# Ordering of the GpSimd residual writes at the hand-over between scan directions

A Trainium2 kernel in raw Bass, reviewed for correctness before it was run.

## The reference

~~~python
import numpy as np
import jax
import jax.numpy as jnp
def _softmax(x, axis=-1):
    return jax.nn.softmax(x, axis=axis)
def _gelu(x):
    return jax.nn.gelu(x, approximate=True)
def _silu(x):
    return jax.nn.silu(x)
def _sigmoid(x):
    return jax.nn.sigmoid(x)
def _layernorm(x, axis=-1, eps=1e-5):
    m = jnp.mean(x, axis=axis, keepdims=True)
    v = jnp.var(x, axis=axis, keepdims=True)
    return (x - m) / jnp.sqrt(v + eps)
def _scatter_add(tgt, idx, src, axis=0):
    return tgt.at[idx].add(src)
def _segment_sum(src, seg, n):
    return jax.ops.segment_sum(src, seg, n)
kernel_name = 'mk_conv_preact_d2_conv_nchw48_2c24cf'
def setup_inputs(seed: int = 0):
    np.random.seed(seed)
    _w = jnp.asarray
    def _rec_inputs():
        import jax
        import jax.numpy as jnp
        _gk = jax.random.key(seed)
        x = -0.0002221 + 1 * jax.random.normal(jax.random.fold_in(_gk, 1), (2, 48, 512, 512), jnp.float32)
        return x
    x = _rec_inputs()
    def _L0_conv_setup():
        import jax, jax.numpy as jnp
        import numpy as np
        from jax import lax
        DIM = 48
        HEADS = 8
        NBLK = 4
        DN = ('NCHW', 'OIHW', 'NCHW')
        EPS = 1e-12
        def _to_blocks(t, b, heads, c, h1, w1, N):
            t = t.reshape(b, heads, c, h1, N, w1, N)
            t = t.transpose(0, 1, 2, 4, 6, 3, 5)
            return t.reshape(b, heads, c * N * N, h1 * w1)
        def _from_blocks(t, b, heads, c, h1, w1, N):
            t = t.reshape(b, heads, c, N, N, h1, w1)
            t = t.transpose(0, 1, 2, 5, 3, 6, 4)
            return t.reshape(b, heads * c, h1 * N, w1 * N)
        key = jax.random.key(seed)
        ks = jax.random.split(key, 5)
        return {'x': jax.random.normal(ks[0], (2, DIM, 512, 512), dtype=jnp.float32), 'qkv_w': jax.random.normal(ks[1], (3 * DIM, DIM, 1, 1), dtype=jnp.float32) * 0.05, 'dw_w': jax.random.normal(ks[2], (3 * DIM, 1, 3, 3), dtype=jnp.float32) * 0.05, 'proj_w': jax.random.normal(ks[3], (DIM, DIM, 1, 1), dtype=jnp.float32) * 0.05, 'temperature': jnp.ones((HEADS, 1, 1), dtype=jnp.float32)}
    _L0_conv_all = _L0_conv_setup()
    _L0_conv_in = {k: v for k, v in _L0_conv_all.items() if k in ('qkv_w', 'dw_w', 'proj_w', 'temperature', )}
    del _L0_conv_all
    def _L1_conv_setup():
        import jax, jax.numpy as jnp
        import numpy as np
        B, C, H, W = (32, 48, 64, 128)
        K = 5
        def _conv1d(x, w, b):
            y = jax.lax.conv_general_dilated(x, w, window_strides=(1,), padding=[(2, 2)], dimension_numbers=('NCH', 'OIH', 'NCH'))
            return y + b[None, :, None]
        key = jax.random.key(seed)
        ks = jax.random.split(key, 7)
        s = 0.02
        return {'x': jax.random.normal(ks[0], (B, C, H, W), dtype=jnp.float32), 'down_w': jax.random.normal(ks[1], (C, C, K), dtype=jnp.float32) * s, 'down_b': jax.random.normal(ks[2], (C,), dtype=jnp.float32) * s, 'right_w': jax.random.normal(ks[3], (C, C, K), dtype=jnp.float32) * s, 'right_b': jax.random.normal(ks[4], (C,), dtype=jnp.float32) * s, 'left_w': jax.random.normal(ks[5], (C, C, K), dtype=jnp.float32) * s, 'left_b': jax.random.normal(ks[6], (C,), dtype=jnp.float32) * s}
    _L1_conv_all = _L1_conv_setup()
    _L1_conv_in = {k: v for k, v in _L1_conv_all.items() if k in ('down_w', 'down_b', 'right_w', 'right_b', 'left_w', 'left_b', )}
    del _L1_conv_all
    return {
        "x": x,
        "L0_conv_qkv_w": _L0_conv_in["qkv_w"],
        "L0_conv_dw_w": _L0_conv_in["dw_w"],
        "L0_conv_proj_w": _L0_conv_in["proj_w"],
        "L0_conv_temperature": _L0_conv_in["temperature"],
        "L1_conv_down_w": _L1_conv_in["down_w"],
        "L1_conv_down_b": _L1_conv_in["down_b"],
        "L1_conv_right_w": _L1_conv_in["right_w"],
        "L1_conv_right_b": _L1_conv_in["right_b"],
        "L1_conv_left_w": _L1_conv_in["left_w"],
        "L1_conv_left_b": _L1_conv_in["left_b"],
    }
def reference(x, L0_conv_qkv_w, L0_conv_dw_w, L0_conv_proj_w, L0_conv_temperature, L1_conv_down_w, L1_conv_down_b, L1_conv_right_w, L1_conv_right_b, L1_conv_left_w, L1_conv_left_b):
    import jax
    import jax.numpy as jnp
    def _L0_conv_ref(x, qkv_w, dw_w, proj_w, temperature):
        import jax, jax.numpy as jnp
        import numpy as np
        from jax import lax
        DIM = 48
        HEADS = 8
        NBLK = 4
        DN = ('NCHW', 'OIHW', 'NCHW')
        EPS = 1e-12
        def _to_blocks(t, b, heads, c, h1, w1, N):
            t = t.reshape(b, heads, c, h1, N, w1, N)
            t = t.transpose(0, 1, 2, 4, 6, 3, 5)
            return t.reshape(b, heads, c * N * N, h1 * w1)
        def _from_blocks(t, b, heads, c, h1, w1, N):
            t = t.reshape(b, heads, c, N, N, h1, w1)
            t = t.transpose(0, 1, 2, 5, 3, 6, 4)
            return t.reshape(b, heads * c, h1 * N, w1 * N)
        b, _, h, w = x.shape
        N = NBLK
        h_pad = -h % N
        w_pad = -w % N
        if h_pad or w_pad:
            x = jnp.pad(x, ((0, 0), (0, 0), (0, h_pad), (0, w_pad)), mode='reflect')
        h_after, w_after = (h + h_pad, w + w_pad)
        h1, w1 = (h_after // N, w_after // N)
        qkv = lax.conv_general_dilated(x, qkv_w, (1, 1), 'VALID', dimension_numbers=DN)
        qkv = lax.conv_general_dilated(qkv, dw_w, (1, 1), ((1, 1), (1, 1)), dimension_numbers=DN, feature_group_count=3 * DIM)
        q, k, v = jnp.split(qkv, 3, axis=1)
        c = DIM // HEADS
        q = _to_blocks(q, b, HEADS, c, h1, w1, N)
        k = _to_blocks(k, b, HEADS, c, h1, w1, N)
        v = _to_blocks(v, b, HEADS, c, h1, w1, N)
        q = q / jnp.maximum(jnp.linalg.norm(q, axis=-1, keepdims=True), EPS)
        k = k / jnp.maximum(jnp.linalg.norm(k, axis=-1, keepdims=True), EPS)
        attn = jnp.einsum('bhcn,bhdn->bhcd', q, k) * temperature
        attn = jax.nn.softmax(attn, axis=-1)
        out = jnp.einsum('bhcd,bhdn->bhcn', attn, v)
        out = _from_blocks(out, b, HEADS, c, h1, w1, N)
        out = lax.conv_general_dilated(out, proj_w, (1, 1), 'VALID', dimension_numbers=DN)
        return out[:, :, :h, :w]
    def _L1_conv_ref(x, down_w, down_b, right_w, right_b, left_w, left_b):
        import jax, jax.numpy as jnp
        import numpy as np
        B, C, H, W = (32, 48, 64, 128)
        K = 5
        def _conv1d(x, w, b):
            y = jax.lax.conv_general_dilated(x, w, window_strides=(1,), padding=[(2, 2)], dimension_numbers=('NCH', 'OIH', 'NCH'))
            return y + b[None, :, None]
        Bb, Cc, Hh, Ww = x.shape
        def step(w, b):
            def f(carry, inp):
                nxt = inp + _conv1d(carry, w, b)
                return (nxt, nxt)
            return f
        xs = jnp.moveaxis(x, 2, 0)
        d0 = xs[0]
        _, d_rest = jax.lax.scan(step(down_w, down_b), d0, xs[1:])
        D = jnp.concatenate([d0[None], d_rest], 0)
        seq = jnp.concatenate([D[Hh - 3::-1], D[Hh - 1:Hh]], 0)
        u0 = D[Hh - 1]
        _, u_rest = jax.lax.scan(step(down_w, down_b), u0, seq)
        U = jnp.concatenate([u0[None], u_rest], 0)[::-1]
        ws = jnp.moveaxis(jnp.moveaxis(U, 0, 2), 3, 0)
        r0 = ws[0]
        _, r_rest = jax.lax.scan(step(right_w, right_b), r0, ws[1:])
        R = jnp.concatenate([r0[None], r_rest], 0)
        l0 = R[Ww - 1]
        _, l_rest = jax.lax.scan(step(left_w, left_b), l0, R[Ww - 2::-1])
        L = jnp.concatenate([l0[None], l_rest], 0)[::-1]
        return jnp.moveaxis(L, 0, 3)
    def _gn(v, G=16, eps=1e-5):
        B_, C_, H_, W_ = v.shape
        g = v.reshape(B_, G, C_ // G, H_, W_)
        m = jnp.mean(g, axis=(2, 3, 4), keepdims=True)
        s = jnp.var(g, axis=(2, 3, 4), keepdims=True)
        return ((g - m) / jnp.sqrt(s + eps)).reshape(v.shape)
    def _ln_c(v, eps=1e-6):
        m = jnp.mean(v, axis=1, keepdims=True)
        s = jnp.var(v, axis=1, keepdims=True)
        return (v - m) / jnp.sqrt(s + eps)
    def _ln_t(v, eps=1e-5):
        m = jnp.mean(v, axis=-1, keepdims=True)
        s = jnp.var(v, axis=-1, keepdims=True)
        return (v - m) / jnp.sqrt(s + eps)
    def _to_tokens(v):
        B_, C_, H_, W_ = v.shape
        return v.reshape(B_, C_, H_ * W_).transpose(0, 2, 1)
    def _from_tokens(t, like):
        B_, C_, H_, W_ = like.shape
        return t.transpose(0, 2, 1).reshape(B_, C_, H_, W_)
    x = x + _L0_conv_ref(_gn(x), L0_conv_qkv_w, L0_conv_dw_w, L0_conv_proj_w, L0_conv_temperature)
    x = x + _L1_conv_ref(_gn(x), L1_conv_down_w, L1_conv_down_b, L1_conv_right_w, L1_conv_right_b, L1_conv_left_w, L1_conv_left_b)
    return x
_drawn_inputs = setup_inputs
def setup_inputs(seed=0):
    import zlib
    import numpy as np
    out = dict(_drawn_inputs(seed))
    spreads = {'L0_conv_temperature': (1.0, 0.6)}
    factors = {'L0_conv_qkv_w': 8.0,
     'L0_conv_dw_w': 8.0,
     'L0_conv_proj_w': 8.0,
     'L1_conv_right_b': 4.413,
     'L1_conv_left_b': 3.663,
     'L1_conv_down_b': 3.069}
    for name, (base, spread) in spreads.items():
        noise = np.random.default_rng([zlib.crc32(name.encode()), seed]).standard_normal(out[name].shape)
        drawn = base * np.exp(spread * noise) if base else spread * noise
        out[name] = jnp.asarray(drawn.astype(out[name].dtype))
    for name, factor in factors.items():
        out[name] = (out[name] * factor).astype(out[name].dtype)
    return out
~~~

## The kernel before

This version failed with a data race:

~~~text
RaceCondition: Single-core race (core 0)
WRITE(lo) without proper synchronization with prior op WRITE(lo) which is Pool instruction #1049, but this WRITE is only synchronized with Pool instructions through #1048.
Prior Instruction I-16266 :  PL TensorTensor wait:S[state_done0]>=R[Pool_tmp_16262] out=[dt.float32r@lo_set+1:[[516, 112], [1, 256]]] in=[dt.float32@lines1_set+15872:[[16384, 112], [1, 256]], dt.float32r@hi_set+259:[[1032, 112], [1, 256]]] op=AluOpType.subtract  update:S[lo_ready0]++1
Current Instruction I-16285 :  PL TensorTensor wait:S[state_done0]>=R[Pool_tmp_16281] out=[dt.float32r@lo_set+1:[[516, 112], [1, 256]]] in=[dt.float32@ring_set+3584:[[4096, 112], [1, 256]], dt.float32r@hi_set+1:[[1032, 112], [1, 256]]] op=AluOpType.subtract  update:S[lo_ready0]++1
~~~

Parts that the change does not touch are left out, as marked.

~~~python
from contextlib import ExitStack
import concourse.bass as bass
from concourse import mybir
F32 = mybir.dt.float32
F32R = mybir.dt.float32r
ALU = mybir.AluOpType
ACT = mybir.ActivationFunctionType
AX = mybir.AxisListType
B, C, H, W = 2, 48, 512, 512
HEADS = 8
HC = C // HEADS
N = 4
TOK = W // N
HD = HC * N * N
ODD = 64
PP = ODD + C
T = 16
G = H // T
NP = T // 2
NB = T // N
W2 = W // 2
K = 5
GN_EPS = 1e-5
WAYS = ("down", "up", "right", "left")
GROUP = C // 16
def flat(ap):
    return ap.rearrange("p a b -> p (a b)")
def program(nc, x, wqkv, dwqkv, projT, temp, down_w, down_b, right_w, right_b, left_w, left_b,
            gstat, gsel, g112, ident, out):
    def dram(name, shape):
        return nc.dram_tensor(name, shape, F32).ap()
# ... lines 32 to 37 left out
    with ExitStack() as whole:
        def sem(name):
            return whole.enter_context(nc.semaphore(name))
        def keep(name, shape, dt=F32):
            return whole.enter_context(nc.sbuf_tensor(name, shape, dt))
        x1_stats = keep("x1_stats", [PP, B, G * NP, 6])
        g112_sb = keep("g112_sb", [PP, PP])
        with ExitStack() as before_scan:
            def until_scan(name, shape, dt=F32):
                return before_scan.enter_context(nc.sbuf_tensor(name, shape, dt))
# ... lines 48 to 69 left out
def setup_and_stats(nc, sem, x, wqkv, dwqkv, gstat, gsel, g112, ident, tap_high, tap_low, edge_high, edge_low,
                    mean0, negmean0, g112_sb, eye):
    CH, FM = 8192, 512
    BC = 128
    NCH = B * C * H * W // BC // CH
    PER = CH // FM
    QKV = 3 * C
    xv = x.rearrange("b c h w -> (b c h w)").rearrange("(p n f) -> p n f", p=BC, f=CH)
    with ExitStack() as ctx:
        def sb(name, shape):
            return ctx.enter_context(nc.sbuf_tensor(name, shape, F32))
# ... lines 81 to 94 left out
        ps_mean = ctx.enter_context(nc.psum_tensor("ps_mean", [BC, 512], F32))
        ps_sel = ctx.enter_context(nc.psum_tensor("ps_sel", [128, 512], F32))
# ... lines 97 to 102 left out
        NPARAM = 4 + 2 * 5 + 8 + 12
# ... lines 104 to 184 left out
def attention(nc, sem, x, tap_high, tap_low, edge_high, edge_low, mean0, negmean0, temp, eye, v_blocks, attT):
    HQ = 2 * HEADS
    QKV = 3 * C
    NT = NB * G
    CASTS = N + 2
    EDGE = 64
    with ExitStack() as ctx:
        def sb(name, shape, dt=F32):
            return ctx.enter_context(nc.sbuf_tensor(name, shape, dt))
# ... lines 194 to 196 left out
        with ExitStack() as inner:
            def sbi(name, shape, dt=F32):
                return inner.enter_context(nc.sbuf_tensor(name, shape, dt))
            def psum(name, shape):
                return inner.enter_context(nc.psum_tensor(name, shape, F32))
# ... lines 202 to 224 left out
            LOADS = 9
# ... lines 226 to 239 left out
            with nc.Block() as block:
                @block.gpsimd
                def _(pool):
                    nc.gpsimd.memset(raw[:], 0.0)
                    nc.gpsimd.memset(raw_edge[:], 0.0)
# ... lines 245 to 497 left out
def softmax(nc, sem, sumsq, ones, gram_sb, temp, eye, attT):
    HQ = 2 * HEADS
    with ExitStack() as ctx:
        def sb(name, shape):
            return ctx.enter_context(nc.sbuf_tensor(name, shape, F32))
# ... lines 503 to 511 left out
        ps = ctx.enter_context(nc.psum_tensor("att_ps", [HD, 2, 512], F32))
# ... lines 513 to 580 left out
def mix_values(nc, sem, b, x, projT, eye, attT, v_blocks, x1_scan, x1_stats):
    NM = N * N // 2
    NBANK = 4
    with ExitStack() as ctx:
        def sb(name, shape):
            return ctx.enter_context(nc.sbuf_tensor(f"{name}_b{b}", shape, F32))
# ... lines 587 to 594 left out
        a_ps = ctx.enter_context(nc.psum_tensor(f"a_ps{b}", [TOK, 2, 512], F32))
        t_ps = ctx.enter_context(nc.psum_tensor(f"t_ps{b}", [PP, NM, TOK], F32))
        o_ps = ctx.enter_context(nc.psum_tensor(f"o_ps{b}", [PP, NBANK, 512], F32))
# ... lines 598 to 752 left out
def scans(nc, sem, weights, x1_stats, g112_sb, x1_scan, d_rows, u_cols, r_cols, l_rows):
    LP = W2
    RING = 8
    LEAD = 4
    NSETS = len(weights)
    TAPS_OF = {"down": 0, "up": 0, "right": 1, "left": 2}
    IN = {"down": 0, "up": 1, "right": 1, "left": 0}
    LOADS = {"down": 4, "up": 2, "right": 1, "left": 1}
    STORES = {"down": 1, "up": 2, "right": 1, "left": 4}
    KEPT = {"down": (0, 0), "up": (1, 1), "right": (1, 0), "left": (1, 1)}
    FIRST_RIGHT = 1 + 2 * B
    with ExitStack() as ctx:
        def sb(name, shape, dt=F32):
            return ctx.enter_context(nc.sbuf_tensor(name, shape, dt))
        def psum(name):
            return ctx.enter_context(nc.psum_tensor(name, [PP, B, 512], F32))
# ... lines 769 to 790 left out
        conv_done, low_done, rough_ready = per_batch("conv_done"), per_batch("low_done"), per_batch("rough_ready")
        hi_ready, state_done, lo_ready = per_batch("hi_ready"), per_batch("state_done"), per_batch("lo_ready")
        normed = sem("normed")
        loaded = {way: [sem(f"{way}_loaded{s}") for s in range(2)] for way in WAYS}
        stored = {way: [sem(f"{way}_stored{s}") for s in range(2)] for way in WAYS}
        laid = {way: sem(f"{way}_laid") for way in ("up", "left")}
        skipped_in, first_right = sem("skipped_in"), sem("first_right")
        def states0(way):
            return W * WAYS.index(way)
        def convs0(way):
            return (W - 1) * WAYS.index(way)
        def arriving(way, s):
            return lines[IN[way]][:, s if way == "down" else 1 - s]
        def leaving(way, s):
            return lines[1 - IN[way]][:, s]
        def landed(way, g, s):
            return 8 * LOADS[way] * (g - s) + 16 * LOADS[way] * (1 - KEPT[way][s])
        def line(way, s, k, b, kept=False):
            if way == "down":
                return arriving(way, s).rearrange("p (b t n) -> p b t n", b=B, t=T)[:, b, k]
            if way == "right":
# ... lines 812 to 824 left out
        with nc.Block() as block:
            @block.sync
            def _(sp):
                def one(t, g):
                    return t[bass.ds(g, 1)]
                def load_down(g, s):
                    for b in range(B):
                        for q in range(2):
                            sp.dma_start(arriving("down", s)[ODD * q:ODD * q + C].rearrange("p (b x) -> p b x", b=B)[:, b],
                                         x1_scan[b, :, bass.ds(g, 1), q].rearrange("c g t n -> c (g t n)")
                                         ).then_inc(loaded["down"][s], 16)
                def load_up(g, s, last=False):
                    rows = arriving("up", s).rearrange("p (t x) -> p t x", t=T)
# ... lines 838 to 847 left out
                def consumed(way, g):
                    for b in range(B):
                        sp.wait_ge(rough_ready[b], states0(way) + T * g - T)
                def store_rows(way, dst, g, s):
                    for b in range(B):
                        sp.wait_ge(state_done[b], states0(way) + T * g + T)
                    sp.dma_start(one(dst, g).rearrange("g p a b c -> (g p) (a b c)"), leaving(way, s)).then_inc(stored[way][s], 16)
                def all_laid(way, g):
# ... lines 856 to 860 left out
                                     tile).then_inc(stored["up"][s], 16)
                def store_left(g, s):
                    all_laid("left", g)
                    for b in range(B):
                        for r in range(2):
                            tile = leaving("left", s)[ODD * r:ODD * r + C].rearrange("p (b g x) -> p b g x", b=B, g=G)[:, b]
                            sp.dma_start(l_rows[b, :, :, r, bass.ds(g * -1 + (G - 1), 1)].rearrange("c g w h t -> c g (w h t)"),
                                         tile).then_inc(stored["left"][s], 16)
                def every_store(way):
                    for s in range(2):
                        sp.wait_ge(stored[way][s], 16 * STORES[way] * (G // 2))
                def first_columns():
                    return arriving("right", 0).rearrange("p (b h t) -> p b h t", b=B, t=T)
                def hand_on(s):
                    all_laid("up", G - 2 + s)
                    rest = leaving("up", s).rearrange("p (b c h t) -> p b c h t", b=B, c=W // T, t=T)
                    for b in range(B):
                        sp.dma_start(first_columns()[:, b, NP * (1 - s):NP * (2 - s)].rearrange("p h t -> p (h t)"),
                                     rest[:, b, 0].rearrange("p h t -> p (h t)")).then_inc(first_right, 16)
                for s in range(2):
                    sp.wait_ge(between_clear, s + 1)
                    load_down(s, s)
                with sp.Fori(1, G // 2) as i:
                    for s in range(2):
                        consumed("down", 2 * i + s)
                        load_down(2 * i + s, s)
                        store_rows("down", d_rows, 2 * i + s - 2, s)
                for s in range(2):
                    store_rows("down", d_rows, G - 2 + s, s)
                for s in range(2):
                    sp.wait_ge(stored["down"][s], 16 * (G // 2 - 1))
                sp.dma_start(skipped[:].rearrange("p b n -> p (b n)"),
                             one(d_rows, G - 3)[:, :, T - 1].rearrange("g p b n -> (g p) (b n)")).then_inc(skipped_in, 16)
                every_store("down")
                for s in range(2):
                    consumed("up", 2 + s)
                    load_up(2 + s, s)
                    all_laid("up", s)
                    store_up(s, s)
                with sp.Fori(2, G // 2 - 1) as i:
                    for s in range(2):
                        consumed("up", 2 * i + s)
                        load_up(2 * i + s, s)
                        all_laid("up", 2 * i + s - 2)
                        store_up(2 * i + s - 2, s)
                for s in range(2):
                    consumed("up", G - 2 + s)
                    load_up(G - 2 + s, s, last=s == 1)
                    all_laid("up", G - 4 + s)
                    store_up(G - 4 + s, s)
                for b in range(B):
                    sp.wait_ge(rough_ready[b], states0("up") + T * (G - 1))
                for s in range(2):
                    sp.wait_ge(stored["up"][s], 16 * STORES["up"] * (G // 2 - 1))
                sp.dma_start(first_columns()[:, :, 2 * NP:], one(u_cols, 0)[:, :, :, 2 * NP:].rearrange("g p b h t -> (g p) b h t")
                             ).then_inc(first_right, 16)
                for s in range(2):
                    hand_on(s)
                    store_up(G - 2 + s, s)
                every_store("up")
                load_right(1, 1)
                with sp.Fori(1, G // 2) as i:
                    for s in range(2):
                        consumed("right", 2 * i + s)
                        load_right(2 * i + s, s)
                        store_rows("right", r_cols, 2 * i + s - 2, s)
                for s in range(2):
                    store_rows("right", r_cols, G - 2 + s, s)
                every_store("right")
                with sp.Fori(1, G // 2) as i:
                    for s in range(2):
                        consumed("left", 2 * i + s)
                        load_left(2 * i + s, s)
                        store_left(2 * i + s - 2, s)
                for s in range(2):
                    store_left(G - 2 + s, s)
                every_store("left")
            @block.tensor
            def _(pe):
                def steps(way, g, start):
                    high, low = w_hi[:, TAPS_OF[way]], w_lo[:, TAPS_OF[way]]
                    done = states0(way) + T * g
                    for k in range(start, 2 * T):
                        for b in range(B):
                            pe.wait_ge(hi_ready[b], done + k)
                            for shift in range(3):
                                last = nc.tensor.matmul(ps[:, b, 0:LP], high[:, shift], hi[:, b, (k - 1) % 2, shift:shift + LP],
                                                        start=shift == 0, stop=shift == 2)
                            last.then_inc(conv_done[b], 1)
                            pe.wait_ge(state_done[b], done + k)
                            for shift in range(3):
                                nc.tensor.matmul(ps_low[:, b, 0:LP], low[:, shift], hi[:, b, (k - 1) % 2, shift:shift + LP],
                                                 start=shift == 0, stop=False)
                            pe.wait_ge(lo_ready[b], done + k)
                            for shift in range(3):
                                last = nc.tensor.matmul(ps_low[:, b, 0:LP], high[:, shift], lo[:, b, shift:shift + LP],
                                                        start=False, stop=shift == 2)
                            last.then_inc(low_done[b], 1)
                pe.wait_ge(mean_ready, 1)
                nc.tensor.matmul(gn_ps[:, 0, 0:B], g112_sb[:], mean[:], start=True, stop=True).then_inc(group_mean, 1)
                pe.wait_ge(var_ready, 1)
                nc.tensor.matmul(gn_ps[:, 1, 0:B], g112_sb[:], var[:], start=True, stop=True).then_inc(group_var, 1)
                pe.wait_ge(taps_ready, 2)
                for way in WAYS:
                    steps(way, 0, 1)
                    with pe.Fori(1, G // 2) as i:
                        steps(way, 2 * i, 0)
            @block.vector
            def _(v):
                n = [0]
                def link(ins):
                    n[0] += 1
                    ins.then_inc(gn1_step, 1)
                    v.wait_ge(gn1_step, n[0])
                nc.vector.memset(w_sb[:], 0.0)
                nc.vector.memset(b_sb[:], 0.0).then_inc(taps_clear, 1)
                for b in range(B):
                    link(nc.vector.bn_aggr(mv[:, b], x1_stats[:, b]))
                nc.vector.tensor_copy(mean[:], mv[:, :, 0]).then_inc(mean_ready, 1)
                nc.vector.memset(hi[:].bitcast(F32), 0.0)
                nc.vector.memset(lo[:].bitcast(F32), 0.0).then_inc(edges_clear, 1)
                v.wait_ge(group_mean, 1)
                link(nc.vector.tensor_copy(gm[:], gn_ps[:, 0, 0:B]))
                link(nc.vector.tensor_tensor(off[:], mean[:], gm[:], ALU.subtract))
                link(nc.vector.tensor_tensor(off[:], off[:], off[:], ALU.mult))
                nc.vector.tensor_tensor(var[:], mv[:, :, 1], off[:], ALU.add).then_inc(var_ready, 1)
                v.wait_ge(group_var, 1)
                nc.vector.tensor_scalar(var[:], gn_ps[:, 1, 0:B], GN_EPS, None, ALU.add).then_inc(sum_ready, 1)
                v.wait_ge(root_ready, 1)
                inverse_root(nc, link, gn1_scale[:], var[:], root[:])
                nc.vector.scalar_tensor_tensor(gn1_bias[:], gm[:], -1.0, gn1_scale[:], ALU.mult, ALU.mult).then_inc(scale_ready, 1)
                v.wait_ge(params, 16 * NSETS * (2 * K + 2))
                nc.vector.tensor_copy(w_hi[:], w_sb[:]).then_inc(taps_ready, 1)
                v.wait_ge(taps_ready, 1)
                nc.vector.tensor_tensor(w_lo[:], w_sb[:], w_hi[:], ALU.subtract).then_inc(taps_ready, 1)
                def arrived(way, g, s, k, kept):
                    if way == "down":
                        if k % 2 == 0:
                            v.wait_ge(normed, T * g + k + 2)
                    elif kept and KEPT[way][s]:
                        if way == "up" and s == 1 and k == T - 1:
                            v.wait_ge(skipped_in, 16)
                    elif k == 0:
                        v.wait_ge(loaded[way][s], landed(way, g, s))
                def room(way, g, s, k, kept):
                    if way in laid:
                        if k % LEAD == 0:
                            v.wait_ge(laid[way], (T // LEAD) * g + k // LEAD - 1)
                    elif k == 0:
                        if not kept:
                            v.wait_ge(stored[way][s], 8 * STORES[way] * (g - s))
                        elif way == "right":
                            v.wait_ge(stored["up"][s], 16 * STORES["up"] * (G // 2))
                def steps(way, g, start, kept=False):
                    done = states0(way) + T * g
                    convs = convs0(way) + T * g
                    bias = b_sb[:, TAPS_OF[way]:TAPS_OF[way] + 1]
                    for k in range(start, 2 * T):
                        s = k // T
                        arrived(way, g + s, s, k % T, kept)
                        if not (kept and way in laid and k < RING):
                            room(way, g + s, s, k % T, kept)
                        for b in range(B):
                            v.wait_ge(conv_done[b], convs + k)
                            nc.vector.scalar_tensor_tensor(rough[:, b, k % 2], ps[:, b, 0:LP], bias, line(way, s, k % T, b, kept),
                                                           ALU.add, ALU.add).then_inc(rough_ready[b], 1)
                            v.wait_ge(low_done[b], convs + k)
                            v.wait_ge(rough_ready[b], done + k + 1)
                            nc.vector.tensor_tensor(state(way, s, k, b), ps_low[:, b, 0:LP], rough[:, b, k % 2],
                                                    ALU.add).then_inc(state_done[b], 1)
                for way in WAYS:
                    if way == "down":
                        arrived(way, 0, 0, 0, True)
                    elif way == "right":
                        v.wait_ge(first_right, 16 * FIRST_RIGHT)
                        room(way, 0, 0, 0, True)
                    else:
                        for b in range(B):
                            v.wait_ge(state_done[b], states0(way))
                    for b in range(B):
                        nc.vector.tensor_copy(rough[:, b, 0], line(way, 0, 0, b, True)).then_inc(rough_ready[b], 1)
                        nc.vector.tensor_copy(state(way, 0, 0, b), line(way, 0, 0, b, True)).then_inc(state_done[b], 1)
                    steps(way, 0, 1, True)
                    with v.Fori(1, G // 2) as i:
                        steps(way, 2 * i, 0)
            @block.gpsimd
            def _(pool):
                def steps(way, g):
                    done = states0(way) + T * g
                    for k in range(2 * T):
                        for b in range(B):
                            pool.wait_ge(hi_ready[b], done + k + 1)
                            pool.wait_ge(state_done[b], done + k + 1)
                            nc.gpsimd.tensor_tensor(lo[:, b, 1:LP + 1], state(way, k // T, k, b), hi[:, b, k % 2, 1:LP + 1],
                                                    ALU.subtract).then_inc(lo_ready[b], 1)
                for s in range(2):
                    nc.gpsimd.memset(arriving("down", s)[32:64], 0.0).then_inc(between_clear, 1)
                pool.wait_ge(between_clear, 2)
                pool.wait_ge(edges_clear, 1)
                for way in WAYS:
                    with pool.Fori(0, G // 2) as i:
                        steps(way, 2 * i)
            @block.scalar
            def _(act):
                def normalise(s, k, n, b):
                    rows = arriving("down", s).rearrange("p (b t n) -> p b t n", b=B, t=T)[:, b, k:k + n]
                    return nc.scalar.activation(rows, rows, ACT.Identity, bias=gn1_bias[:, b:b + 1], scale=gn1_scale[:, b:b + 1])
                def lay(way, s, k, j):
                    b, m = (j // 4, j % 4) if way == "up" else (j // 2, j % 2)
                    at = RING - LEAD - k % RING
                    if way == "left":
                        to = leaving(way, s).rearrange("p (b n t) -> p b n t", b=B, t=T)[:, b, :, T - LEAD - k + 2 * m:T - LEAD - k + 2 * m + 2]
                        return nc.scalar.copy(to, ring[:, at + 2 * m:at + 2 * m + 2, b].rearrange("p t n -> p n t"))
                    r, q = m // 2, m % 2
                    h = (T - LEAD - k) // 2
                    tile = leaving(way, s).rearrange("p (b c h m q) -> p b h c m q", b=B, c=W // T, h=NP, q=2)
                    rows = ring[ODD * q:ODD * q + C, at + r:at + LEAD:2, b]
                    return nc.scalar.copy(tile[ODD * r:ODD * r + C, b, h:h + LEAD // 2, :, :, q],
                                          rows.rearrange("p t (c m) -> p t c m", c=W // T))
                def lay_block(way, g, s, k, at, of):
                    n_ops = 8 if way == "up" else 4
                    if at == 0 and k == 0 and not (isinstance(g, int) and g < 2):
                        act.wait_ge(stored[way][s], 8 * STORES[way] * (g - s))
                    if at == 0:
                        for b in range(B):
                            act.wait_ge(state_done[b], states0(way) + T * g + k + LEAD)
                    for j in range(n_ops * at // of, n_ops * (at + 1) // of):
                        ins = lay(way, s, k, j)
                    if at == of - 1:
                        ins.then_inc(laid[way], 1)
                def steps(way, g, first=False, last=False):
                    for k in range(2 * T):
                        for b in range(B):
                            act.wait_ge(rough_ready[b], states0(way) + T * g + k + 1)
                            nc.scalar.copy(hi[:, b, k % 2, 1:LP + 1], rough[:, b, k % 2]).then_inc(hi_ready[b], 1)
                            if way in laid and not (first and k < LEAD):
                                behind = k - LEAD - k % LEAD
                                gone, s = (g + behind // T, behind // T) if behind >= 0 else (g - 1, 1)
                                lay_block(way, gone, s, behind % T, 2 * (k % LEAD) + b, 2 * LEAD)
                        if way == "down":
                            ahead = k - k % 2 + LEAD
                            if ahead < 2 * T or not last:
                                s = (ahead // T) % 2
                                group = g + ahead // T
                                if ahead % T == 0 and k % 2 == 0:
                                    act.wait_ge(loaded[way][s], landed(way, group, s))
                                normalise(s, ahead % T, 2, k % 2).then_inc(normed, 1)
                act.wait_ge(taps_clear, 1)
                for n, (taps, bias) in enumerate(weights):
                    for r in range(2):
                        act.dma_start(b_sb[ODD * r:ODD * r + C, n:n + 1], bias).then_inc(params, 16)
                        for shift in range(3):
                            for q in range(2):
                                k = 2 * (shift - 1) + r - q + K // 2
                                if 0 <= k < K:
                                    act.dma_start(w_sb[ODD * r:ODD * r + C, n, shift, ODD * q:ODD * q + C],
                                                  taps[k]).then_inc(params, 16)
                act.wait_ge(sum_ready, 1)
                nc.scalar.activation(root[:], var[:], ACT.Sqrt).then_inc(root_ready, 1)
                act.wait_ge(edges_clear, 1)
                act.wait_ge(scale_ready, 1)
                act.wait_ge(loaded["down"][0], landed("down", 0, 0))
                for k in range(0, LEAD, 2):
                    for b in range(B):
                        normalise(0, k, 2, b).then_inc(normed, 1)
                for way in WAYS:
                    steps(way, 0, first=True)
                    with act.Fori(1, G // 2 - 1) as i:
                        steps(way, 2 * i)
                    steps(way, G - 2, last=True)
                    if way in laid:
                        for at in range(2 * LEAD):
                            lay_block(way, G - 1, 1, T - LEAD, at, 2 * LEAD)
def final_sum(nc, sem, x1_scan, l_rows, out):
    FP = 128
    RUN = T * W
    NCH = B * C * G // FP
    with ExitStack() as ctx:
        def sb(name, shape):
            return ctx.enter_context(nc.sbuf_tensor(name, shape, F32))
        xt = sb("fin_x", [FP, 2, 2, T, W2])
        lt = sb("fin_l", [FP, 2, 2, W // T, NP, T])
        o_t = sb("fin_out", [FP, 2, T, W])
        x_in = [sem(f"fin_x_in{s}") for s in range(2)]
        l_in = [sem(f"fin_l_in{s}") for s in range(2)]
        added = sem("fin_added")
        stored = [sem(f"fin_stored{s}") for s in range(2)]
        x_runs = x1_scan.rearrange("b c g q t w -> (b c g q t w)").rearrange("(j p f) -> j p f", p=FP, f=RUN)
        l_runs = l_rows.rearrange("b c g r w h t -> (b c g r w h t)").rearrange("(j p f) -> j p f", p=FP, f=RUN)
        o_runs = out.rearrange("b c h w -> (b c h w)").rearrange("(j p f) -> j p f", p=FP, f=RUN)
        with nc.Block() as block:
            @block.sync
            def _(sp):
                def load(j, s):
                    sp.dma_start(xt[:, s].rearrange("p q t w -> p (q t w)"),
                                 x_runs[bass.ds(j, 1)].rearrange("j p f -> (j p) f")).then_inc(x_in[s], 16)
                    sp.dma_start(lt[:, s].rearrange("p r c h t -> p (r c h t)"),
                                 l_runs[bass.ds(j, 1)].rearrange("j p f -> (j p) f")).then_inc(l_in[s], 16)
                for s in range(2):
                    load(s, s)
                with sp.Fori(1, NCH // 2) as i:
                    for s in range(2):
                        sp.wait_ge(added, 2 * i + s - 1)
                        load(2 * i + s, s)
            @block.scalar
            def _(act):
                def store(j, s):
                    act.wait_ge(added, j + 1)
                    act.dma_start(o_runs[bass.ds(j, 1)].rearrange("j p f -> (j p) f"),
                                  o_t[:, s].rearrange("p t w -> p (t w)")).then_inc(stored[s], 16)
                with act.Fori(0, NCH // 2) as i:
                    for s in range(2):
                        store(2 * i + s, s)
                for s in range(2):
                    act.wait_ge(stored[s], 16 * (NCH // 2))
            @block.vector
            def _(v):
                def add(j, s, first):
                    v.wait_ge(x_in[s], 8 * (j - s) + 16)
                    v.wait_ge(l_in[s], 8 * (j - s) + 16)
                    if not first:
                        v.wait_ge(stored[s], 8 * (j - s))
                    for r in range(2):
                        for q in range(2):
                            ins = nc.vector.tensor_tensor(
                                o_t[:, s, r:T:2, q:W:2].rearrange("p h (c m) -> p h c m", m=NP),
                                xt[:, s, q, r:T:2].rearrange("p h (c m) -> p h c m", m=NP),
                                lt[:, s, r, :, :, q:T:2].rearrange("p c h m -> p h c m"), ALU.add)
                    ins.then_inc(added, 1)
                for s in range(2):
                    add(s, s, True)
                with v.Fori(1, NCH // 2) as i:
                    for s in range(2):
                        add(2 * i + s, s, False)
def constants():
    import numpy as np
    parts = 128 // (B * 16)
    group = np.arange(128) // parts
    same = (group[:, None] == group[None, :]).astype(np.float32) / np.float32(parts)
    chan = np.arange(B * C) // GROUP
    gsel = np.zeros((128, 2, B, 128), np.float32)
    taps = np.concatenate([np.arange(32)] * 3 + [np.arange(32, C)] * 2)
    edge = np.concatenate([np.arange(32, C)] * 8)
    g112 = np.zeros((PP, PP), np.float32)
    for lay, of in enumerate((taps, edge)):
        for b in range(B):
            gsel[:, lay, b] = (group[:, None] == chan[None, b * C + of]) / np.float32(parts)
    own = (chan[:C, None] == chan[None, :C]).astype(np.float32) / np.float32(GROUP)
    for r in range(2):
        for q in range(2):
            g112[ODD * r:ODD * r + C, ODD * q:ODD * q + C] = own / 2
    return {"gstat": same, "gsel": gsel, "g112": g112, "ident": np.eye(TOK, dtype=np.float32)}
def kernel(**inputs):
    import numpy as np
    import concourse.bacc as bacc
    from concourse.bass_utils import run_bass_kernel_spmd as run
    a = {k: np.asarray(v) for k, v in inputs.items()}
    qkv = a["L0_conv_qkv_w"].reshape(3, HEADS, HC, C)
    dw = a["L0_conv_dw_w"].reshape(3, HEADS, HC, 3, 3)[..., ::-1]
    arrays = {
        "x": a["x"],
        "wqkv": np.concatenate([qkv[:2].transpose(3, 1, 0, 2).reshape(C, 2 * C), qkv[2].reshape(C, C).T], 1),
        "dwqkv": np.concatenate([dw[:2].transpose(3, 4, 1, 0, 2).reshape(3, 3, 2 * C),
                                 dw[2].transpose(2, 3, 0, 1).reshape(3, 3, C)], 2),
        "projT": a["L0_conv_proj_w"].reshape(C, C).T,
        "temp": a["L0_conv_temperature"].reshape(1, HEADS),
    }
    for way in ("down", "right", "left"):
        arrays[f"{way}_w"] = a[f"L1_conv_{way}_w"].transpose(2, 1, 0)
        arrays[f"{way}_b"] = a[f"L1_conv_{way}_b"].reshape(C, 1)
    arrays.update(constants())
    arrays = {k: np.ascontiguousarray(v) for k, v in arrays.items()}
    nc = bacc.Bacc("TRN2", target_bir_lowering=False, num_devices=1)
    args = {k: nc.dram_tensor(k, v.shape, mybir.dt.from_np(v.dtype), kind="ExternalInput").ap() for k, v in arrays.items()}
    out = nc.dram_tensor("out", (B, C, H, W), F32, kind="ExternalOutput").ap()
    program(nc, out=out, **args)
    r = run(nc, [arrays], core_ids=[0])
    return r.results[0]["out"]
~~~

## The change

Each of the four directional scans computes one state per step, and GpSimd writes its low part, state minus `hi`, into the single `lo` buffer of each batch. TensorE does not consume the residual of a direction's last state, so nothing ordered that write before the first residual write of the next direction. The change makes GpSimd wait, before the loop of each direction after "down", until `lo_ready[b]` has reached `states0(way)` for both batches. All residual writes of the previous direction are then complete before `lo` is written again.

~~~diff
--- before.py
+++ after.py
@@ -1057,8 +1057,11 @@
                     nc.gpsimd.memset(arriving("down", s)[32:64], 0.0).then_inc(between_clear, 1)
                 pool.wait_ge(between_clear, 2)
                 pool.wait_ge(edges_clear, 1)
                 for way in WAYS:
+                    if way != "down":
+                        for b in range(B):
+                            pool.wait_ge(lo_ready[b], states0(way))
                     with pool.Fori(0, G // 2) as i:
                         steps(way, 2 * i)
             @block.scalar
             def _(act):
~~~

## The check

The check is the build for the chip, then a run in the instruction-level simulator with its race detector on. The run must end, and the outputs must be finite and agree with the reference within bounds. The ways it can end:

A. it passes
B. a data race: two accesses to the same memory (SBUF, PSUM or DRAM) that nothing orders, a PSUM bank conflict among them
C. a semaphore race: a wait that different increments can meet, or an increment or clear that is not ordered with a wait and can change what the wait sees
D. deadlock or hang: instructions wait on each other for ever, whether the build finds the cycle, the simulator stops, or the run times out
E. NaN or inf turns up in an output or on the way
F. wrong values: finite, but they differ from the reference by more than the check allows
G. a read of memory that was never written or still holds another tile's data, or an access out of bounds
H. the build refuses the kernel: no space, an operand or instruction that the hardware rules do not allow, or a check of the builder such as low-precision accumulation
I. the chip stops the program with an error

## The review, before the run

**The new wait.** GpSimd increments `lo_ready[b]` once per `(k, b)`. That is 32 per `steps` call and 16 trips of `pool.Fori(0, G // 2)`, so 512 per direction. `states0` gives 512, 1024 and 1536, so each wait is met exactly by the last increment of the previous direction. Only GpSimd increments this semaphore. The waits depend on GpSimd work already issued, so they add no deadlock and no ambiguous increment. The reported write-after-write on `lo` is closed for all three hand-overs.

**`lo` against TensorE.** Low matmul 511 finishes before `low_done` 511, then `state_done` 512, then the copy that makes 513, which GpSimd waits for. Safe.

**`ps`, `ps_low`, `rough` at the hand-over.**
- `ps`: TensorE waits for `hi_ready` 513, which follows `rough_ready` 513 and so the last read of `ps`. Safe.
- `ps_low`: TensorE waits for `state_done` 513, and VectorE waited for 512 before that copy. Safe.
- `rough[:, b, 1]` at "up" k=1: `conv_done` 512 follows `hi_ready` 513, so ScalarE's read of the old value is done. Safe.

**`hi`, slot 0 at "up" k=0.** The previous GpSimd reader is residual 511. `rough_ready` 513 follows `state_done` 512, `low_done` 511 and TensorE's wait for `lo_ready` 511. Safe.

**`hi`, slot 1 at "up" k=1.** This is the place that deserves the least trust. The previous GpSimd reader is the last residual of "down", number 512 (k=31), which reads `hi[:, b, 1, 1:LP + 1]`. The old message shows that operand as `hi_set+259` for batch 0. ScalarE overwrites the slot with `nc.scalar.copy(hi[:, b, k % 2, 1:LP + 1], ...)`.

In steady state, ScalarE's write at step k is ordered after GpSimd's read at k-2. TensorE waited for `lo_ready[b]` at `done + k - 1` before issuing convolution k, and the order travels through `conv_done` and `rough_ready`. The first `steps(way, 0, 1)` of a direction starts at k=1, so the k=0 link, a wait for `lo_ready` 512, is absent.

For batch 0 at "up" k=1:
- ScalarE waits for `rough_ready[0] >= 514`.
- VectorE produced that after `conv_done[0] >= 512`.
- TensorE produced that after `pe.wait_ge(hi_ready[b], done + k)`, which is 513. Its latest `lo_ready` waits were 511 for both batches.
- `hi_ready[0]` 513 comes from ScalarE, after a VectorE copy that also knows GpSimd only through residual 511.

No other wait helps. `room` is skipped for the kept rows while `k < RING`, `arrived` waits for nothing here, and `lay_block` does not start before k=4. The old message agrees with this count: the chain through `state_done` reached GpSimd instruction #1048 (residual 511 of batch 1), while the last read of batch 0 is #1049.

The new wait sits only in GpSimd's queue. Its effect reaches TensorE at `lo_ready[0] >= 513`, and TensorE waits for that after issuing batch 0's convolution for k=1. So ScalarE's write of `hi[:, 0, 1]` has no order against GpSimd's read in #1049.

Batch 1 is covered. VectorE waits for `low_done[0]` 512 before batch 1's `rough`, and that follows `lo_ready[0]` 513, which now follows both batches' 512. The same gap recurs for batch 0 at "right" and "left".

In time GpSimd has probably finished, so values would likely be right. A detector working on happens-before should still report the write against the earlier read.

**Other checks.** The rows GpSimd reads in `lines` are overwritten by `load_up` only after `rough_ready` 528, which follows `lo_ready` 513 and later. `ring` slots are reused eight steps later. Shapes, dtypes, space and numerics are untouched by the change.

Chances: A 11%, B 79%, C 2%, D 2%, E 1%, F 3%, G 1%, H 0.5%, I 0.5%.

Forecast: B.

## The result

The version failed with a data race.

~~~text
RaceCondition: Single-core race (core 0)
WRITE(hi) without proper synchronization with prior op READ(hi) which is Pool instruction #1049, but this WRITE is only synchronized with Pool instructions through #1048.
Prior Instruction I-16266 :  PL TensorTensor wait:S[state_done0]>=R[Pool_tmp_16262] out=[dt.float32r@lo_set+1:[[516, 112], [1, 256]]] in=[dt.float32@lines1_set+15872:[[16384, 112], [1, 256]], dt.float32r@hi_set+259:[[1032, 112], [1, 256]]] op=AluOpType.subtract  update:S[lo_ready0]++1
Current Instruction I-17698 : ACT TensorCopy wait:S[rough_ready0]>=514 out=[dt.float32r@hi_set+259:[[1032, 112], [1, 256]]] in=[dt.float32@rough_set+256:[[1024, 112], [1, 256]]]  update:S[hi_ready0]++1
~~~

## The repair

A later version passed the same check. Against the failing version:

~~~diff
--- before.py
+++ after.py
@@ -1089,18 +1089,20 @@
                             act.wait_ge(state_done[b], states0(way) + T * g + k + LEAD)
                     for j in range(n_ops * at // of, n_ops * (at + 1) // of):
                         ins = lay(way, s, k, j)
                     if at == of - 1:
                         ins.then_inc(laid[way], 1)
                 def steps(way, g, first=False, last=False):
                     for k in range(2 * T):
                         for b in range(B):
                             act.wait_ge(rough_ready[b], states0(way) + T * g + k + 1)
+                            if first and k == 1 and way != "down":
+                                act.wait_ge(lo_ready[b], states0(way))
                             nc.scalar.copy(hi[:, b, k % 2, 1:LP + 1], rough[:, b, k % 2]).then_inc(hi_ready[b], 1)
                             if way in laid and not (first and k < LEAD):
                                 behind = k - LEAD - k % LEAD
                                 gone, s = (g + behind // T, behind // T) if behind >= 0 else (g - 1, 1)
                                 lay_block(way, gone, s, behind % T, 2 * (k % LEAD) + b, 2 * LEAD)
                         if way == "down":
                             ahead = k - k % 2 + LEAD
                             if ahead < 2 * T or not last:
                                 s = (ahead // T) % 2
~~~

## Why

**The operation left without a consumer.** GpSimd's `steps` computes one residual per state and batch, and each residual reads `hi[:, b, k % 2, 1:LP + 1]`. TensorE waits for a residual only when the next step of the same direction needs it. The last state of a direction has no next step, so TensorE has no wait for its residual before the first convolution of the next direction.

**Identifying the two instructions.**
- The Pool instruction reads `lines1_set+15872`, which is 8192 + 15 × 512: half 1, row 15, batch 0. It also reads `hi_set+259`, which is batch 0, slot 1. That is k=31.
- The ScalarE copy waits for `rough_ready0` at 514. This is `states0(way) + T * g + k + 1` with 512, g=0 and k=1, so it is the second copy of "up". It writes the same slot 1.
- The Pool read is the one from the last trip of "down", residual 512. In an earlier trip, the read would be covered by the waits below.

**The steady chain.** ScalarE's write at step k must follow GpSimd's read at step k-2. TensorE carries that order. In its step k-1, the line `pe.wait_ge(lo_ready[b], done + k)` runs with the loop variable one lower, so it waits for the residual of step k-2 before TensorE issues the convolution of step k. `conv_done` releases VectorE, and `rough_ready` releases ScalarE.

**Where it breaks.** In "up", TensorE begins with `steps(way, 0, 1)`, so step k=0, which would have waited for `lo_ready` 512, does not exist. The events for batch 0 are:
1. TensorE's last `lo_ready` waits in "down" are 480 + 31 = 511, for both batches.
2. In "up" at k=1, TensorE waits for `hi_ready[0]` 513 and issues the convolution. `conv_done[0]` reaches 512.
3. VectorE writes `rough[:, 0, 1]`, and `rough_ready[0]` reaches 514.
4. ScalarE overwrites `hi[:, 0, 1]`.

TensorE's next `lo_ready` wait, for 513, comes after step 2 in its queue. ScalarE therefore knows of GpSimd only through residual 511 of batch 1. In loop order that instruction stands directly before residual 512 of batch 0, which matches "through #1048" against #1049.

**What the change did.** `pool.wait_ge(lo_ready[b], states0(way))` orders GpSimd's next write of `lo` after #1049, and the earlier message no longer appears. It sits only in GpSimd's queue and cannot hold back ScalarE's copy for batch 0 at k=1. The `hi` conflict lies in lines that the change did not touch, so the earlier version had it too. The earlier report named a different pair.

**The repair.** It adds `act.wait_ge(lo_ready[b], states0(way))` before the copy at `first and k == 1 and way != "down"`. `lo_ready[b]` at 512 is the increment of residual 512, so the read has completed before the write. This is a real ordering and does not merely silence the check.
- It adds no cycle. Residual 512 waits only for `hi_ready` and `state_done` at 512, both from the direction that has ended.
- k=0 needs no such wait. It writes slot 0, whose last GpSimd reader is residual 511, and TensorE already waited for that.
- "down" has no earlier direction.

The GpSimd wait from the change remains in the passing version and has nothing to do with `hi` for batch 0.

**Not settled.**
- The conflicts on entering "right" and "left" follow from the same code, but no run reports them.
- For batch 1 the new wait looks redundant. VectorE reaches that batch only after `low_done[0]` 512, which follows `lo_ready[0]` 513 and GpSimd's new waits. A repair for batch 0 alone was not run.

## On a chip

Probably only the checker objects. A late read in residual 512 would spoil only `lo[:, 0, 1:LP + 1]`, which TensorE never uses for that state and which the next residual overwrites in full, after the new GpSimd wait and before `lo_ready` 513. This rests on the code alone, since no run on a chip is shown.

## The review in hindsight

The forecast was right, and it named the buffer, the batch, the slot, both instructions and the wait for 514. The deciding step was: "The first `steps(way, 0, 1)` of a direction starts at k=1, so the k=0 link, a wait for `lo_ready` 512, is absent." It followed the order of `hi` through TensorE, VectorE and ScalarE, and asked what each engine knew of GpSimd at that point. It also saw that the new wait reaches TensorE only through `lo_ready` 513, behind the convolution that releases ScalarE.

One argument was weaker than the code allows. The review wrote "In time GpSimd has probably finished, so values would likely be right", which is a guess about timing. The code gives a firmer reason: the residual that could be spoiled is never consumed and is fully overwritten.

## What to carry to other kernels

When the order for reusing a buffer travels through a consumer's wait, check the first and last trips, where that consumer may be skipped. When a race report names an instruction that nobody waits for, list all its operands: here the write of `lo` and the read of `hi` were both unordered. A wait added in one engine's queue orders only that engine and whatever waits on it afterwards, so trace every later writer of each operand separately.
